# A change to a kernel

A Trainium2 kernel in raw Bass. Each change is traced through the code before it is run; then its result is given, and at the end why.

## The inputs

From the reference program:

~~~python
kernel_name = 'mk_adaln_ffn_d1_seqx_r8_3f3190'
~~~

The reference program's inputs, by name, type and shape:

~~~text
x: float32 [8, 256, 128]
cond_8: float32 [8, 8]
L0_cond_skill_gate: float32 [8, 128, 512]
L0_cond_skill_up: float32 [8, 128, 512]
L0_cond_skill_down: float32 [8, 512, 128]
L0_cond_shared_gate: float32 [128, 512]
L0_cond_shared_up: float32 [128, 512]
L0_cond_shared_down: float32 [512, 128]
L0_ffn_shared_w1: float32 [256, 128]
L0_ffn_shared_w2: float32 [128, 256]
L0_ffn_expert_w1: float32 [8, 256, 128]
L0_ffn_expert_w2: float32 [8, 128, 256]
L0_ffn_router_w: float32 [8, 128]
L0_ffn_ln_gamma: float32 [128]
L0_ffn_ln_beta: float32 [128]
~~~

## The kernel

This version passes the check below. Parts that the changes do not touch are left out, as marked.

~~~python
from contextlib import ExitStack
import concourse.bass as bass
from concourse import mybir
P = 128
ALU = mybir.AluOpType
ACT = mybir.ActivationFunctionType
F32 = mybir.dt.float32
F16 = mybir.dt.float16
U32 = mybir.dt.uint32
AX = mybir.AxisListType.X
WS = 256.0
LN_EPS = 1e-5
MIN_SCALE = 1e-5
def span(start, size):
    return slice(start, start + size) if isinstance(start, int) else bass.ds(start, size)
def moe_adaln_ffn(nc, x, cond, g_w, u_w, d_w, sg_w, su_w, sd_w, fs1, fs2, fe1, fe2, router, gamma, beta, out):
    B, S, D = x.shape
    E, _, I = g_w.shape
    NE, F, _ = fe1.shape
    assert (B, S, D, E, I, NE, F) == (8, 256, P, 8, 512, 8, 256)
    T = B * S
    BT = 2 * S
    NB = T // BT
    NT = BT // P
    NJ = S // P
    W = 3 * I
    SH = E
    NF = NE + 1
    FC = F // P
    K2 = 2
    DOWN_LAG = 3
    SHQ = 2 * B
    NQ = SHQ + 4 * B
    NG = 2
    GB = NB // NG
    GN = GB * NT
    GT = GN + NE - 1
    GU = -(-GT // 4)
    def unit_tiles(j):
        return min(4, GT - (j % GU) * 4)
    UNITS = ([("shared", n) for n in range(GB)] + [("tiles", j) for j in range(GU)]
             + [("shared", n) for n in range(GB, NB)] + [("tiles", j) for j in range(GU, NG * GU)])
    NU = len(UNITS)
    sorted_dram = [nc.dram_tensor(f"sorted_scratch{g}", (GT * P, D), F32, kind="Internal").ap() for g in range(NG)]
    routed_dram = [nc.dram_tensor(f"routed_scratch{g}", (GT * P, D), F32, kind="Internal").ap() for g in range(NG)]
    with ExitStack() as ctx:
        def sb(name, shape, dt=F32):
            return ctx.enter_context(nc.sbuf_tensor(name, shape, dt))
        def sem(name):
            return ctx.enter_context(nc.semaphore(name))
# ... lines 51 to 61 left out
        routerT = sb("routerT", [P, NE])
# ... lines 63 to 71 left out
        SH_SLOT = 4
        SLOTS = [3] + [e // 2 + 1 if e % 2 else e // 2 - 1 for e in range(1, E)]
        region = sb("region", [P, 5 * W])
        w16 = sb("w16", [P, (E + 1) * 2 * W], F16)
        w2q = region[:, 0:NF * F]
        tern1T = region[:, NF * F:NF * F + NF * F // 2].bitcast(F16)
        at = NF * F + NF * F // 2
        hx16 = [region[:, at + r * BT:at + (r + 1) * BT].bitcast(F16).rearrange("p (h t) -> p h t", h=2)
                for r in range(2)]
        at += 2 * BT
        s_sb = [region[:, at + r * BT:at + (r + 1) * BT] for r in range(4)]
        assert at + 4 * BT <= 5 * W
        f1_raw = sb("f1_raw", [P, NF * F])
        f2_raw = sb("f2_raw", [P, NF * F])
        scales = sb("scales", [P, NF * 3])
        sums = sb("sums", [P, NF * 3])
        halves = sb("halves", [P, 2, NF * 3])
        abs_junk = sb("abs_junk", [P, 2 * F], F16)
        above1 = sb("above1", [P, F], F16)
        below1 = sb("below1", [P, F], F16)
        above2 = sb("above2", [P, F])
        below2 = sb("below2", [P, F])
        tern1 = sb("tern1", [P, NF * F], F16)
        g_sb = sb("g_sb", [P, 2, 2 * S])
        a_sb = sb("a_sb", [P, 2, 2 * S])
        a16 = sb("a16", [P, 4, 2, 2 * S], F16)
        shared = sb("shared", [P, T])
        c_sb = sb("c_sb", [P, BT])
# ... lines 100 to 106 left out
        h_all = sb("h_all", [P, T])
# ... lines 108 to 132 left out
        def bank(name):
            return ctx.enter_context(nc.psum_tensor(name, [P, 512], F32))
# ... lines 135 to 137 left out
        ps_a = bank("ps_a")
        ps_b = bank("ps_b")
# ... lines 140 to 167 left out
        ahi_done = sem("ahi_done")
        alo_pool = sem("alo_pool")
        alo_dve = sem("alo_dve")
        down_done = sem("down_done")
# ... lines 172 to 177 left out
        norm_done = sem("norm_done")
        t2_done = sem("t2_done")
        h_done = sem("h_done")
        logits_done = sem("logits_done")
        lmax_done = sem("lmax_done")
        ldif_done = sem("ldif_done")
# ... lines 184 to 188 left out
        slots_ready = sem("slots_ready")
# ... lines 190 to 193 left out
        abs_done = sem("abs_done")
        thr_done = sem("thr_done")
        tstep = sem("tstep")
        tern_done = sem("tern_done")
        wq_done = sem("wq_done")
        tern_in = [sem("tern_in_shared"), sem("tern_in_routed")]
        w2t_done = sem("w2t_done")
        w2_done = sem("w2_done")
# ... lines 202 to 218 left out
        def w_cols(e, part, col):
            return span(e * (2 * W) + (part * W + col), P)
        def raw_cols(slot, part):
            return region[:, span(slot * W + part * I, I)]
        def raw_down(slot):
            return raw_cols(slot, 2).rearrange("p (c d) -> p c d", d=D)
        def w_hi(e, col, size):
            return span(e * (2 * W) + col, size)
        def w_lo(e, col, size):
            return span(e * (2 * W) + (W + col), size)
        def spread(ap, n):
            return ap.unsqueeze(2).broadcast_to([P, ap.shape[1], n])
        def over_rows(ap, n):
            return ap.unsqueeze(1).broadcast_to([P, n, ap.shape[1]])
        def alo_of(Q):
            return (alo_pool, Q + 1) if Q < SHQ else (alo_dve, Q - SHQ + 1)
        def shared_units(u):
            return sum(kind == "shared" for kind, _ in UNITS[:u])
        def tile_units(u):
            return sum(kind == "tiles" for kind, _ in UNITS[:u])
        def unit_rows(j):
            first = j % GU * 4 * P
            return slice(first, first + unit_tiles(j) * P)
        def z_parts(u):
            kind, at = UNITS[u]
            return 2 if kind == "shared" else -(-unit_tiles(at) // 2)
        def z_before(u):
            return 2 * u
        @block.sync
        def _(sp):
            def load_x(n):
                sp.dma_start(x_tok[:, n * BT:(n + 1) * BT].rearrange("p (b r) -> p b r", b=2),
                             x[2 * n:2 * n + 2].rearrange("b (p j) d -> p b (j d)", j=NJ)).then_inc(x_in[n], 16)
            def load_expert(e):
                slot, done = SLOTS[e], expert_in[e % 2]
                if e >= 2:
                    sp.wait_ge(done, 48 * (e // 2))
                users = [at for at in range(e) if SLOTS[at] == slot]
                if slot == SH_SLOT or users:
                    sp.wait_ge(wlo_done, max(users[-1] + 2, 3) if users else 1)
                sp.dma_start(raw_cols(slot, 0), g_w[e]).then_inc(done, 16)
                sp.dma_start(raw_cols(slot, 1), u_w[e]).then_inc(done, 16)
                sp.dma_start(raw_down(slot), d_w[e].rearrange("(c p) d -> p c d", p=P)).then_inc(done, 16)
# ... lines 262 to 272 left out
            for e in range(2, E):
                load_expert(e)
                if e == 3:
                    sp.dma_start(f1_raw[:, 0:F].rearrange("p (c d) -> p c d", d=D),
                                 fs1.rearrange("(c p) d -> p c d", p=P)).then_inc(ffn_in, 16)
                    sp.dma_start(f2_raw[:, 0:F], fs2).then_inc(ffn_in, 16)
                if e == 4:
                    sp.dma_start(f1_raw[:, F:].rearrange("p (c d) -> p c d", d=D),
# ... lines 281 to 289 left out
            for f in range(NF):
                sp.wait_ge(tern_done, f + 1)
                for c in range(FC):
                    cols = slice(f * F + c * P, f * F + (c + 1) * P)
                    sp.dma_start(tern1T[:, cols], tern1[:, cols], transpose=True).then_inc(tern_in[f > 0], 16)
            for j in range(NG * GU):
                g, n = j // GU, unit_tiles(j)
# ... lines 297 to 307 left out
        def _(pe):
# ... lines 309 to 324 left out
            def down(Q, e):
                if Q < SHQ:
                    batch, first, final = Q // 2, Q % 2 == 0, Q % 2 == 1
                    if first and batch >= 2:
                        pe.wait_ge(out_taken, batch - 1)
                    if Q == 0:
                        pe.wait_ge(wlo_done, 1)
                else:
                    batch, first, final = (Q - SHQ) // 4, Q % 4 == 0, Q % 4 == 3
                    if first:
                        pe.wait_ge(out_taken, B + batch - 1)
                alo, count = alo_of(Q)
                pe.wait_ge(alo, count)
                dst = ps_out[batch % 2][:, 0:S]
                for m in range(2):
                    col = 2 * I + (2 * (Q % 2) + m) * P
                    hi, lo = (a16[:, Q % 4, part, m * S:(m + 1) * S] for part in range(2))
                    pe.matmul(dst, w16[:, w_cols(e, 0, col)], hi, start=first and m == 0, stop=False)
                    pe.matmul(dst, w16[:, w_cols(e, 0, col)], lo, start=False, stop=False)
                    last = pe.matmul(dst, w16[:, w_cols(e, 1, col)], hi, start=False, stop=final and m == 1)
                last.then_inc(down_done, 1)
            def x_transpose(n):
                pe.wait_ge(x_in[n], 16)
                if n >= 2:
                    pe.wait_ge(xlo_done, n - 1)
                for t in range(NT):
                    last = pe.transpose(x_bank[n][:, t * P:(t + 1) * P],
                                        x_tok[:, (n * NT + t) * P:(n * NT + t + 1) * P], ident[:, :])
                last.then_inc(xt_done, 1)
            def to_tokens(n):
                pe.wait_ge(out_taken, B + 2 * n + 2)
                if n >= 1:
                    pe.wait_ge(ldif_done, n)
                for t in range(NT):
                    last = pe.transpose(ps_a[:, t * P:(t + 1) * P], c_sb[:, t * P:(t + 1) * P], ident[:, :])
                last.then_inc(t1_done, 1)
            def to_features(n, bank_free, count):
                pe.wait_ge(norm_done, n + 1)
                pe.wait_ge(bank_free, count)
                for t in range(NT):
                    last = pe.transpose(ps_b[:, t * P:(t + 1) * P], norm[:, n * NT + t, :], ident[:, :])
                last.then_inc(t2_done, 1)
            def logits(n):
                pe.wait_ge(h_done, n + 1)
                for t in range(NT):
                    cols = slice((n * NT + t) * P, (n * NT + t + 1) * P)
                    last = pe.matmul(ps_a[:, t * NE:(t + 1) * NE], h_all[:, cols], routerT[:, :],
                                     start=True, stop=True)
                last.then_inc(logits_done, 1)
            def second_weights(k, bank_free, count):
                pe.wait_ge(bank_free, count)
                for f in range(2 * k, min(2 * k + 2, NF)):
                    pe.wait_ge(wq_done, f + 1)
                    for c in range(FC):
                        last = pe.transpose(ps_b[:, (f % 2) * F + c * P:(f % 2) * F + (c + 1) * P],
                                            f2_raw[:, f * F + c * P:f * F + (c + 1) * P], ident[:, :])
                last.then_inc(w2t_done, 1)
            def ranks(g, bank_):
                pe.wait_ge(chosen_done, GB * (g + 1))
                wide = (GN + 1) * NE
                picks = chosen_e[:, g, :, :].rearrange("p t e -> p (t e)")
                pe.matmul(bank_[:, 0:wide], earlier[:, :], picks, start=True, stop=False)
                for s in range(1, GN + 1):
                    last = pe.matmul(bank_[:, s * NE:wide], ones[:, :], picks[:, 0:wide - s * NE], start=False,
                                     stop=s == GN)
                last.then_inc(rank_done, 1)
            def chosen(m):
                at = (m // 2) * 8 + m % 2
                return pe.value_load(top_i[0:1, at:at + 1], min_val=0, max_val=E - 1)
# ... lines 394 to 404 left out
            pe.wait_ge(small_in, 48)
            pe.transpose(ps_b[:, 0:NE], router_sb[:, :], ident[0:NE, 0:NE]).then_inc(rt_ready, 1)
            pe.wait_ge(pick, 2 * B)
            pe.wait_ge(wlo_done, E + 1)
            experts += [chosen(0)] * 2
            for Q in range(SHQ, NQ):
                i, q = divmod(Q - SHQ, 8)
                gate_up(Q, experts[Q])
                if Q % 2 == 1 and Q < NQ - 1:
                    experts += [chosen((Q - SHQ) // 2 + 1)] * 2
                if i >= 2 and q == 0:
                    to_features(i - 2, w2_done, i - 1)
                if i >= 2 and q == 2:
                    logits(i - 2)
                if (i, q) == (1, 2):
                    second_weights(0, rt_copied, 1)
                if (i, q) == (2, 3):
                    second_weights(1, h_done, 1)
                if i >= 1 and q == 4:
                    to_tokens(i - 1)
                if (i, q) == (3, 5):
                    pe.wait_ge(h_done, 2)
                    ranks(0, ps_b)
                if (i, q) == (3, 7):
                    second_weights(2, slots_ready, 1)
                down(Q - DOWN_LAG, experts[Q - DOWN_LAG])
            def sorted_T(j):
                pe.wait_ge(hs_in[j % 2], 16 * (j // 2 + 1))
                if j >= 2:
                    pe.wait_ge(ht_taken, j - 1)
                else:
                    pe.wait_ge(out_taken, 2 * B - 1 + j)
                for t in range(unit_tiles(j)):
                    last = pe.transpose(ps_hT[j % 2][:, t * P:(t + 1) * P], hs_sb[j % 2][:, t, :], ident[:, :])
                last.then_inc(ht_done, 1)
            def expert_of(j, t):
                at = j % GU * 4 + t
                return pe.value_load(tile_e[0:1, j // GU, at:at + 1], min_val=1, max_val=NE)
            tile_experts = {}
            def first_layer(u):
                kind, at = UNITS[u]
                pe.wait_ge(hx_done, u + 1)
                if kind == "tiles":
                    pe.wait_ge(tiles_ready, at // GU + 1)
                    tile_experts[u] = [expert_of(at, t) for t in range(unit_tiles(at))]
                if kind == "shared":
                    pe.wait_ge(tern_in[0], 16 * FC)
                else:
                    pe.wait_ge(tern_in[1], 16 * FC * NE)
                for k in range(2):
                    if u == 0:
                        pe.wait_ge((gelu_done, prod_done)[k], NQ - 1)
                    else:
                        pe.wait_ge(silu_done, z_before(u) + k - 1)
                    if kind == "shared":
                        w = tern1T[:, k * P:(k + 1) * P]
                        for part in range(2):
                            last = pe.matmul(ps_z[k][:, :], w, hx16[u % 2][:, part, :], start=part == 0, stop=part == 1)
                    else:
                        for t in range(2 * k, min(2 * k + 2, unit_tiles(at))):
                            for c in range(FC):
                                w = tern1T[:, bass.ds(tile_experts[u][t] * F + c * P, P)]
                                col = (t % 2) * F + c * P
                                for part in range(2):
                                    last = pe.matmul(ps_z[k][:, col:col + P], w,
                                                     hx16[u % 2][:, part, t * P:(t + 1) * P],
                                                     start=part == 0, stop=part == 1)
                    last.then_inc(z_done, 1)
            def second_layer(u):
                kind, at = UNITS[u]
                pe.wait_ge(w2_done, 1 if u < GB else 5)
                if u < 2:
                    pe.wait_ge((gelu_done, prod_done)[u], NQ)
                elif UNITS[u - 2][0] == "shared":
                    pe.wait_ge(base_done, shared_units(u - 1))
                else:
                    pe.wait_ge(y_copied, tile_units(u - 1))
                pe.wait_ge(silu_done, z_before(u) + 2)
                for t in range(NT if kind == "shared" else unit_tiles(at)):
                    for c in range(FC):
                        if kind == "shared":
                            s = s_sb[(2 * u + c) % 4][:, t * P:(t + 1) * P]
                            w = w2q[:, c * P:(c + 1) * P]
                        else:
                            col = (t % 2) * F + c * P
                            s = s_sb[(2 * u + t // 2) % 4][:, col:col + P]
                            w = w2q[:, bass.ds(tile_experts[u][t] * F + c * P, P)]
                        last = pe.matmul(ps_y[u % 2][:, t * P:(t + 1) * P], s, w, start=c == 0, stop=c == FC - 1)
                last.then_inc(y_done, 1)
            first_layer(0)
            down(NQ - 3, experts[NQ - 3])
            down(NQ - 2, experts[NQ - 2])
            to_features(2, w2_done, 3)
            first_layer(1)
            down(NQ - 1, experts[NQ - 1])
            second_layer(0)
            logits(2)
            second_weights(3, h_done, 3)
            sorted_T(0)
            second_layer(1)
            to_tokens(3)
            second_weights(4, w2_done, 4)
            sorted_T(1)
            first_layer(2)
            sorted_T(2)
            to_features(3, w2_done, 5)
            first_layer(3)
            second_layer(2)
            logits(3)
            sorted_T(3)
            first_layer(4)
            second_layer(3)
            pe.wait_ge(ldif_done, 4)
            ranks(1, ps_a)
            first_layer(5)
            second_layer(4)
            first_layer(6)
            second_layer(5)
            first_layer(7)
            second_layer(6)
            sorted_T(4)
            second_layer(7)
# ... lines 527 to 538 left out
        def _(act):
# ... lines 540 to 544 left out
            def shared_hi(part):
                act.wait_ge(shared_in[part], 16)
                act.activation(w16[:, w_hi(SH, part * I, I)], raw_cols(SH_SLOT, part), ACT.Copy,
                               scale=WS).then_inc(whi_done, 1)
            def x_hi(n):
                act.wait_ge(xt_done, n + 1)
                act.activation(x16[:, 0, n * BT:(n + 1) * BT], x_bank[n][:, :], ACT.Copy).then_inc(xhi_done, 1)
            def expert_hi(e, slot, part, done, loads):
                act.wait_ge(expert_in[done], loads)
                act.activation(w16[:, w_hi(e, part * I, I)], raw_cols(slot, part), ACT.Copy,
                               scale=WS).then_inc(whi_done, 1)
            def gelu(Q):
                act.wait_ge(gate_done, Q + 1)
                if Q >= 2:
                    act.wait_ge(prod_done, Q - 1)
                act.activation(g_sb[:, Q % 2, :], ps_gate[Q % 2][:, :], ACT.Gelu_apprx_tanh,
                               scale=1.0 / WS).then_inc(gelu_done, 1)
            def act_part_hi(Q):
                act.wait_ge(prod_done, Q + 1)
                if Q >= 4:
                    act.wait_ge(down_done, Q - 3)
                act.activation(a16[:, Q % 4, 0, :], a_sb[:, Q % 2, :], ACT.Copy).then_inc(ahi_done, 1)
            shared_hi(0)
            x_hi(0)
# ... lines 569 to 590 left out
            def abs_sums(f):
                if f >= 1:
                    act.wait_ge(abs_done, f)
                for c in range(FC):
                    act.activation(abs_junk[:, c * P:(c + 1) * P], f1_raw[:, (f * FC + c) * P:(f * FC + c + 1) * P],
                                   ACT.Abs, scale=1.0 / D, accum_out=sums[:, 3 * f + c:3 * f + c + 1])
                act.activation(abs_junk[:, F:2 * F], f2_raw[:, f * F:(f + 1) * F], ACT.Abs, scale=1.0 / F,
                               accum_out=sums[:, 3 * f + FC:3 * f + FC + 1]).then_inc(abs_done, 1)
            def second_weights(k):
                cols = slice(2 * k * F, min(2 * k + 2, NF) * F)
                act.wait_ge(w2t_done, k + 1)
                act.activation(w2q[:, cols], ps_b[:, 0:cols.stop - cols.start], ACT.Copy).then_inc(w2_done, 1)
            def normalise(n):
                act.wait_ge(rstd_done, n + 1)
                for t in range(NT):
                    last = act.activation(norm[:, n * NT + t, :], ps_a[:, t * P:(t + 1) * P], ACT.Identity,
                                          bias=shift[:, t:t + 1], scale=rstd[:, t:t + 1])
                last.then_inc(norm_done, 1)
            def features(n):
                act.wait_ge(t2_done, n + 1)
                act.activation(h_all[:, n * BT:(n + 1) * BT], ps_b[:, :], ACT.Identity, bias=beta_sb[:, :],
                               scale=gamma_sb[:, :]).then_inc(h_done, 1)
            act.wait_ge(small_in, 48)
            act.wait_ge(ffn_in, 64)
            act.wait_ge(rt_ready, 1)
            act.activation(routerT[:, :], ps_b[:, 0:NE], ACT.Copy).then_inc(rt_copied, 1)
            abs_sums(0)
            for Q in range(SHQ, NQ):
                i, q = divmod(Q - SHQ, 8)
                gelu(Q)
                act_part_hi(Q - 1)
                if i == 0 and q in (1, 3, 5):
                    abs_sums(q // 2 + 1)
                if i == 1 and q in (1, 3, 7):
                    abs_sums((4, 5, None, 6)[q // 2])
                if i == 2 and q in (1, 3):
                    abs_sums(7 + q // 2)
                if (i, q) == (1, 2):
                    second_weights(0)
                if (i, q) == (2, 3):
                    second_weights(1)
                if (i, q) == (3, 7):
                    second_weights(2)
                if i >= 1 and q == 6:
                    normalise(i - 1)
                if i >= 2 and q == 0:
                    features(i - 2)
            def sorted_features(j):
                n = unit_tiles(j) * P
                act.wait_ge(ht_done, j + 1)
                if j >= 2:
                    act.wait_ge(hx_done, UNITS.index(("tiles", j - 2)) + 1)
                act.activation(hsT[j % 2][:, 0:n], ps_hT[j % 2][:, 0:n], ACT.Identity, bias=beta_sb[:, :],
                               scale=gamma_sb[:, :]).then_inc(ht_taken, 1)
            def expert_of(j, t):
                at = j % GU * 4 + t
                return act.value_load(tile_e[0:1, j // GU, at:at + 1], min_val=1, max_val=NE)
            def silu(u):
                kind, at = UNITS[u]
                if u >= 2:
                    act.wait_ge(y_done, u - 1)
                if kind == "tiles":
                    act.wait_ge(tiles_ready, at // GU + 1)
                    of = [expert_of(at, t) for t in range(unit_tiles(at))]
                for k in range(2):
                    act.wait_ge(z_done, z_before(u) + k + 1)
                    if kind == "shared":
                        last = act.activation(s_sb[(2 * u + k) % 4][:, :], ps_z[k][:, :], ACT.Silu,
                                              scale=scales[:, k:k + 1])
                    else:
                        for t in range(2 * k, min(2 * k + 2, unit_tiles(at))):
                            for c in range(FC):
                                col = (t % 2) * F + c * P
                                last = act.activation(s_sb[(2 * u + k) % 4][:, col:col + P], ps_z[k][:, col:col + P],
                                                      ACT.Silu, scale=scales[:, bass.ds(of[t] * 3 + c, 1)])
                    last.then_inc(silu_done, 1)
            def store_routed(u):
# ... lines 668 to 673 left out
                               ACT.Copy).then_inc(y_copied, 1)
                act.wait_ge(y_copied, j + 1)
                act.dma_start(routed_dram[j // GU][unit_rows(j)].rearrange("(i p) d -> p i d", p=P),
                              y_sb[j % 2][:, 0:n, :]).then_inc(y_stored[j % 2], 16)
            act_part_hi(NQ - 1)
            act.wait_ge(thr_done, NF)
            silu(0)
            features(2)
            silu(1)
            second_weights(3)
            sorted_features(0)
            normalise(3)
            second_weights(4)
            sorted_features(1)
            silu(2)
            sorted_features(2)
            features(3)
            silu(3)
            store_routed(2)
# ... lines 693 to 696 left out
            store_routed(4)
            act.wait_ge(ldif_done, NB)
            act.activation(lth[:, :, :], ldif[:, :, :], ACT.Tanh, scale=0.5).then_inc(gate_tanh, 1)
            silu(6)
# ... lines 701 to 715 left out
        def _(dve):
            def weight_lo(e, slot, part):
                return dve.scalar_tensor_tensor(out=w16[:, w_lo(e, part * I, I)], in0=raw_cols(slot, part),
                                                scalar=WS, in1=w16[:, w_hi(e, part * I, I)],
                                                op0=ALU.mult, op1=ALU.subtract)
            def x_lo(n):
                dve.wait_ge(xhi_done, n + 1)
                dve.tensor_tensor(x16[:, 1, n * BT:(n + 1) * BT], x_bank[n][:, :], x16[:, 0, n * BT:(n + 1) * BT],
                                  ALU.subtract).then_inc(xlo_done, 1)
            for part in range(2):
                dve.wait_ge(whi_done, part + 1)
# ... lines 727 to 731 left out
            for b in range(B):
                dve.max(top_v[:, b, :], cond_sb[:, b, :]).then_inc(pick, 1)
                dve.wait_ge(pick, 2 * b + 1)
                dve.max_index(top_i[:, b * 8:(b + 1) * 8], top_v[:, b, :], cond_sb[:, b, :]).then_inc(pick, 1)
            dve.tensor_tensor(top_d[:, :], top_v[:, :, 1], top_v[:, :, 0], ALU.subtract).then_inc(pick, 1)
            def product(Q, weight):
                dve.wait_ge(gelu_done, Q + 1)
                dve.wait_ge(gu_done, Q + 1)
                if Q >= 2:
                    alo, count = alo_of(Q - 2)
                    dve.wait_ge(alo, count)
                dve.scalar_tensor_tensor(out=a_sb[:, Q % 2, :], in0=g_sb[:, Q % 2, :], scalar=weight,
                                         in1=ps_up[Q % 2][:, :], op0=ALU.mult, op1=ALU.mult).then_inc(prod_done, 1)
            def act_part_lo(Q):
                dve.wait_ge(ahi_done, Q + 1)
                dve.wait_ge(down_done, Q - 3)
                dve.tensor_tensor(a16[:, Q % 4, 1, :], a_sb[:, Q % 2, :], a16[:, Q % 4, 0, :],
                                  ALU.subtract).then_inc(alo_dve, 1)
            def take_shared(b):
                dve.wait_ge(down_done, 2 * b + 2)
                dve.tensor_scalar(shared[:, b * S:(b + 1) * S], ps_out[b % 2][:, 0:S], 1.0 / (WS * WS), None,
                                  ALU.mult).then_inc(out_taken, 1)
            for Q in range(SHQ):
                i, q = divmod(Q, 4)
# ... lines 756 to 785 left out
            def take_batch(b):
                n = b // 2
                dve.wait_ge(down_done, SHQ + 4 * b + 4)
                if b % 2 == 0 and n >= 1:
                    dve.wait_ge(t1_done, n)
                dve.scalar_tensor_tensor(out=c_sb[:, (b % 2) * S:(b % 2 + 1) * S], in0=ps_out[b % 2][:, 0:S],
                                         scalar=1.0 / (WS * WS), in1=shared[:, b * S:(b + 1) * S],
                                         op0=ALU.mult, op1=ALU.add).then_inc(out_taken, 1)
            def statistics(n):
                dve.wait_ge(t1_done, n + 1)
                for t in range(NT):
                    last = dve.bn_stats(stats[:, t, :], ps_a[:, t * P:(t + 1) * P])
                last.then_inc(stats_done, 1)
                dve.wait_ge(stats_done, 2 * n + 1)
                for t in range(NT):
                    last = dve.bn_aggr(mean_var[:, t, :], stats[:, t, :])
                last.then_inc(stats_done, 1)
                dve.wait_ge(stats_done, 2 * n + 2)
                if n >= 1:
                    dve.wait_ge(rstd_done, n)
                dve.tensor_scalar(var_e[:, :], mean_var[:, :, 1], LN_EPS, None, ALU.add)
                dve.tensor_scalar(neg_mean[:, :], mean_var[:, :, 0], -1.0, None, ALU.mult).then_inc(var_done, 1)
            def choose(n):
                g, at = divmod(n, GB)
                lg = ps_a[:, 0:NT * NE].rearrange("p (t e) -> p t e", e=NE)
                mine = ldif[:, n * NT:(n + 1) * NT, :]
                dve.wait_ge(logits_done, n + 1)
                dve.tensor_reduce(lmax[:, :], lg, AX, ALU.max).then_inc(lmax_done, 1)
                dve.wait_ge(lmax_done, n + 1)
                dve.tensor_tensor(mine, lg, spread(lmax[:, :], NE), ALU.subtract).then_inc(ldif_done, 1)
                dve.wait_ge(ldif_done, n + 1)
                dve.scalar_tensor_tensor(out=score[:, :, :], in0=mine, scalar=0.0, in1=rank_desc[:, :, :],
                                         op0=ALU.is_ge, op1=ALU.mult).then_inc(score_done, 1)
                dve.wait_ge(score_done, n + 1)
                dve.tensor_reduce(smax[:, :], score[:, :, :], AX, ALU.max).then_inc(smax_done, 1)
                dve.wait_ge(smax_done, n + 1)
                dve.tensor_tensor(chosen_e[:, g, at * NT:(at + 1) * NT, :], score[:, :, :], spread(smax[:, :], NE),
                                  ALU.is_equal).then_inc(chosen_done, 1)
            SS = 8
            def sort(g, bank_):
                picks = chosen_e[:, g, 0:GN, :]
                rank = bank_[:, 0:GN * NE].rearrange("p (t e) -> p t e", e=NE)
                count = bank_[:, GN * NE:(GN + 1) * NE]
                dve.wait_ge(sort_const, 1)
                dve.wait_ge(rank_done, g + 1)
                dve.tensor_tensor(over[:, :, :], spread(count, GN), tile_start[:, :, :], ALU.is_gt).then_inc(sstep, 1)
                dve.wait_ge(sstep, SS * g + 1)
                dve.tensor_reduce(n_tiles[:, :], over[:, :, :], AX, ALU.add).then_inc(sstep, 1)
                dve.wait_ge(sstep, SS * g + 2)
                dve.tensor_tensor(n_below[:, :, :], over_rows(n_tiles[:, :], NE), below_e[:, :, :],
                                  ALU.mult).then_inc(sstep, 1)
                dve.wait_ge(sstep, SS * g + 3)
                dve.tensor_reduce(first_tile[:, :], n_below[:, :, :], AX, ALU.add).then_inc(sstep, 1)
                dve.wait_ge(sstep, SS * g + 4)
                dve.tensor_tensor(end_tile[:, :], first_tile[:, :], n_tiles[:, :], ALU.add)
                dve.scalar_tensor_tensor(out=place[:, :, :], in0=over_rows(first_tile[:, :], GN), scalar=float(P),
                                         in1=rank, op0=ALU.mult, op1=ALU.add).then_inc(sstep, 1)
                dve.wait_ge(sstep, SS * g + 5)
                dve.tensor_tensor(place[:, :, :], place[:, :, :], picks, ALU.mult).then_inc(sstep, 1)
                dve.wait_ge(sstep, SS * g + 6)
                dve.tensor_tensor(past[:, :, :], tile_no[:, :, :], over_rows(end_tile[:, :], GT), ALU.is_ge)
                dve.tensor_reduce(slot_f[:, :], place[:, :, :], AX, ALU.add).then_inc(sstep, 1)
                dve.wait_ge(sstep, SS * g + 7)
                dve.tensor_scalar(slot_u[:, g, :], slot_f[:, :], 0.0, None,
                                  ALU.add).then_inc(slots_ready, 1)
                dve.tensor_reduce(tile_f[:, :], past[:, :, :], AX, ALU.add).then_inc(sstep, 1)
                dve.wait_ge(sstep, SS * g + 8)
                dve.tensor_scalar(tile_e[:, g, :], tile_f[:, :], float(NE - 1), 1.0, ALU.min,
                                  ALU.add).then_inc(tiles_ready, 1)
            def split(u):
                kind, at = UNITS[u]
                dst = hx16[u % 2]
                if kind == "shared":
                    n, src = BT, h_all[:, at * BT:(at + 1) * BT]
                    dve.wait_ge(h_done, at + 1)
                else:
                    n = unit_tiles(at) * P
                    src = hsT[at % 2][:, 0:n]
                    dve.wait_ge(ht_taken, at + 1)
                if u >= 2:
                    dve.wait_ge(z_done, z_before(u - 1))
                dve.tensor_copy(dst[:, 0, 0:n], src).then_inc(hx_hi, 1)
                dve.wait_ge(hx_hi, u + 1)
                dve.tensor_tensor(dst[:, 1, 0:n], src, dst[:, 0, 0:n], ALU.subtract).then_inc(hx_done, 1)
            def add_shared(u):
                n = UNITS[u][1]
                mine = x_tok[:, n * BT:(n + 1) * BT]
                dve.wait_ge(y_done, u + 1)
                dve.tensor_tensor(mine, ps_y[u % 2][:, :], mine, ALU.add).then_inc(base_done, 1)
            dve.wait_ge(pick, 2 * B + 2)
            for Q in range(SHQ, NQ):
                i, q = divmod(Q - SHQ, 8)
                b = (Q - SHQ) // 4
                product(Q, mix_w[:, 2 * b + q // 2 % 2:2 * b + q // 2 % 2 + 1])
                if Q > SHQ:
                    act_part_lo(Q - 1)
                if Q in (SHQ + 1, SHQ + 3):
                    take_shared(B - 2 + (Q - SHQ) // 2)
                if i >= 2 and q == 2:
                    choose(i - 2)
                if i >= 1 and q == 2:
                    take_batch(2 * i - 1)
                if i >= 1 and q == 5:
                    statistics(i - 1)
                if (i, q) == (3, 6):
                    sort(0, ps_b)
                if (i, q) == (2, 6):
                    split(0)
                if (i, q) == (3, 1):
                    split(1)
                if q == 7:
                    take_batch(2 * i)
            act_part_lo(NQ - 1)
            take_batch(B - 1)
            choose(2)
            add_shared(0)
            statistics(3)
            split(2)
            split(3)
            add_shared(1)
            split(4)
            choose(3)
            split(5)
            sort(1, ps_a)
            split(6)
            split(7)
            dve.wait_ge(gate_tanh, 1)
            dve.tensor_scalar(lden[:, :, :], lth[:, :, :], -1.0, 1.0, ALU.mult, ALU.add).then_inc(gstep, 1)
            dve.wait_ge(gstep, 1)
            dve.reciprocal(lden[:, :, :], lden[:, :, :]).then_inc(gstep, 1)
            dve.wait_ge(gstep, 2)
            dve.scalar_tensor_tensor(out=lex[:, :, :], in0=lth[:, :, :], scalar=1.0, in1=lden[:, :, :],
                                     op0=ALU.add, op1=ALU.mult).then_inc(gstep, 1)
            dve.wait_ge(gstep, 3)
            dve.tensor_reduce(lsum[:, :], lex[:, :, :], AX, ALU.add).then_inc(gstep, 1)
            dve.wait_ge(gstep, 4)
            dve.reciprocal(prob[:, :], lsum[:, :]).then_inc(prob_done, 1)
            def finish(n):
                dve.wait_ge(base_done, NB)
                dve.wait_ge(prob_done, 1)
                dve.wait_ge(gathered[n // GB], 16 * GN)
                for t in range(n * NT, (n + 1) * NT):
                    mine = x_tok[:, t * P:(t + 1) * P]
                    last = dve.scalar_tensor_tensor(out=mine, in0=routed[:, t, :], scalar=prob[:, t:t + 1], in1=mine,
                                                    op0=ALU.mult, op1=ALU.add)
                last.then_inc(out_ready, 1)
# ... lines 932 to 940 left out
        def _(pool):
# ... lines 942 to 956 left out
                      allow_small_or_imprecise_dtypes=True)
            pool.wait_ge(const_step, 5)
            pool.affine_select(out=earlier[:, :], in_=ones[:, :], compare_op=ALU.is_gt, fill=0.0, base=0,
                               pattern=[[1, P]], channel_multiplier=-1)
            pool.affine_select(out=below_e[:, :, :], in_=below_e[:, :, :], compare_op=ALU.is_gt, fill=0.0, base=0,
                               pattern=[[1, NE], [-1, NE]], channel_multiplier=0).then_inc(sort_const, 1)
            pool.wait_ge(expert_in[0], 48)
            pool.tensor_scalar(w16[:, w_hi(0, 0, W)], region[:, SLOTS[0] * W:(SLOTS[0] + 1) * W], WS, None,
                               ALU.mult).then_inc(e0_hi, 1)
            for Q in range(SHQ):
                pool.wait_ge(ahi_done, Q + 1)
                if Q >= 4:
                    pool.wait_ge(down_done, Q - 3)
                pool.tensor_tensor(a16[:, Q % 4, 1, :], a_sb[:, Q % 2, :], a16[:, Q % 4, 0, :],
                                   ALU.subtract).then_inc(alo_pool, 1)
            def round_first(f):
                all3 = slice(3 * f, 3 * f + 3)
                pool.wait_ge(abs_done, f + 1)
                pool.tensor_scalar(scales[:, all3], sums[:, all3], MIN_SCALE, None, ALU.max).then_inc(tstep, 1)
                pool.wait_ge(tstep, 3 * f + 1)
                for sign in range(2):
                    last = pool.tensor_scalar(halves[:, sign, all3], scales[:, all3], 0.5 - sign, None, ALU.mult)
                last.then_inc(thr_done, 1)
                pool.wait_ge(thr_done, f + 1)
                for sign, (dst, op) in enumerate(((above1, ALU.is_gt), (below1, ALU.is_lt))):
                    for c in range(FC):
                        cols = slice(f * F + c * P, f * F + (c + 1) * P)
                        last = pool.tensor_scalar(dst[:, c * P:(c + 1) * P], f1_raw[:, cols],
                                                  halves[:, sign, 3 * f + c:3 * f + c + 1], None, op)
                last.then_inc(tstep, 1)
                pool.wait_ge(tstep, 3 * f + 2)
                pool.tensor_tensor(tern1[:, f * F:(f + 1) * F], above1[:, :], below1[:, :],
                                   ALU.subtract).then_inc(tern_done, 1)
                pool.wait_ge(tern_done, f + 1)
            def round_second(f):
                two = slice(3 * f + FC, 3 * f + 3)
                f2 = f2_raw[:, f * F:(f + 1) * F]
                for sign, (dst, op) in enumerate(((above2, ALU.is_gt), (below2, ALU.is_lt))):
                    last = pool.tensor_scalar(dst[:, :], f2, halves[:, sign, two], scales[:, two], op, ALU.mult)
                last.then_inc(tstep, 1)
                pool.wait_ge(tstep, 3 * f + 3)
                pool.tensor_tensor(f2, above2[:, :], below2[:, :], ALU.subtract).then_inc(wq_done, 1)
                pool.wait_ge(wq_done, f + 1)
            def deviation(n):
                pool.wait_ge(var_done, n + 1)
                if n >= 1:
                    pool.wait_ge(norm_done, n)
                pool.tensor_tensor(rstd[:, :], var_e[:, :], neg_half[:, :], ALU.pow).then_inc(pow_done, 1)
                pool.wait_ge(pow_done, n + 1)
                pool.tensor_tensor(shift[:, :], neg_mean[:, :], rstd[:, :], ALU.mult).then_inc(rstd_done, 1)
                pool.wait_ge(rstd_done, n + 1)
            def scatter(g):
                pool.wait_ge(slots_ready, g + 1)
                pool.wait_ge(norm_done, GB * (g + 1))
                pool.wait_ge(cleared, 16 * NG)
                for t in range(GN):
                    pool.indirect_dma_start(out=sorted_dram[g],
                                            out_offset=bass.IndirectOffsetOnAxis(ap=slot_u[:, g, t:t + 1], axis=0),
                                            in_=norm[:, g * GN + t, :], in_offset=None).then_inc(scattered[g], 16)
            def gather(g):
                last = (g + 1) * GU - 1
                pool.wait_ge(y_stored[last % 2], 16 * (last // 2 + 1))
                pool.wait_ge(y_stored[(last - 1) % 2], 16 * ((last - 1) // 2 + 1))
                for t in range(GN):
                    pool.indirect_dma_start(out=routed[:, g * GN + t, :], out_offset=None, in_=routed_dram[g],
                                            in_offset=bass.IndirectOffsetOnAxis(ap=slot_u[:, g, t:t + 1], axis=0)
                                            ).then_inc(gathered[g], 16)
            for f in range(NF):
                round_first(f)
                if f in (3, 5, 7):
                    deviation((f - 3) // 2)
                round_second(f)
            scatter(0)
            deviation(3)
            scatter(1)
            gather(0)
            gather(1)
_INS = ["x", "cond_8", "L0_cond_skill_gate", "L0_cond_skill_up", "L0_cond_skill_down", "L0_cond_shared_gate",
        "L0_cond_shared_up", "L0_cond_shared_down", "L0_ffn_shared_w1", "L0_ffn_shared_w2", "L0_ffn_expert_w1",
        "L0_ffn_expert_w2", "L0_ffn_router_w", "L0_ffn_ln_gamma", "L0_ffn_ln_beta"]
def kernel(**inputs):
# ... lines 1038 to 1042 left out
    for name in _INS:
        a = np.ascontiguousarray(inputs[name])
        arrays[f"in_{name}"] = a
        args.append(nc.dram_tensor(f"in_{name}", a.shape, mybir.dt.from_np(a.dtype), kind="ExternalInput").ap())
    out = nc.dram_tensor("out", arrays["in_x"].shape, F32, kind="ExternalOutput").ap()
# ... lines 1048 to 1051 left out
~~~

## The check

Each version is built for the chip and then run in the instruction-level simulator with its race detector on. The run must end, and the outputs must be finite and agree with the reference within bounds. A version can fail by a data race, a semaphore race, a deadlock, NaN or inf, wrong values, a read of memory that it has not written, or a refusal by the build. The simulator fills memory that was never written with NaN and refuses most reads of bytes that still belong to an earlier tile.

## Change 1, to the kernel above

~~~diff
--- before.py
+++ after.py
@@ -31,6 +31,7 @@
     DOWN_LAG = 3
     SHQ = 2 * B
     NQ = SHQ + 4 * B
+    LO_POOL = NQ - 4
     NG = 2
     GB = NB // NG
     GN = GB * NT
@@ -87,7 +88,6 @@
         sums = sb("sums", [P, NF * 3])
         halves = sb("halves", [P, 2, NF * 3])
         abs_junk = sb("abs_junk", [P, 2 * F], F16)
-        above1 = sb("above1", [P, F], F16)
         below1 = sb("below1", [P, F], F16)
         above2 = sb("above2", [P, F])
         below2 = sb("below2", [P, F])
@@ -231,7 +231,7 @@
         def over_rows(ap, n):
             return ap.unsqueeze(1).broadcast_to([P, n, ap.shape[1]])
         def alo_of(Q):
-            return (alo_pool, Q + 1) if Q < SHQ else (alo_dve, Q - SHQ + 1)
+            return (alo_pool, Q + 1) if Q < LO_POOL else (alo_dve, Q - LO_POOL + 1)
         def shared_units(u):
             return sum(kind == "shared" for kind, _ in UNITS[:u])
         def tile_units(u):
@@ -413,7 +413,7 @@
                 if Q % 2 == 1 and Q < NQ - 1:
                     experts += [chosen((Q - SHQ) // 2 + 1)] * 2
                 if i >= 2 and q == 0:
-                    to_features(i - 2, w2_done, i - 1)
+                    to_features(i - 2, w2_done, 2 * i - 3)
                 if i >= 2 and q == 2:
                     logits(i - 2)
                 if (i, q) == (1, 2):
@@ -422,11 +422,13 @@
                     second_weights(1, h_done, 1)
                 if i >= 1 and q == 4:
                     to_tokens(i - 1)
+                if (i, q) == (2, 5):
+                    second_weights(2, w2_done, 2)
+                if (i, q) == (3, 2):
+                    second_weights(3, h_done, 2)
                 if (i, q) == (3, 5):
-                    pe.wait_ge(h_done, 2)
+                    pe.wait_ge(w2_done, 4)
                     ranks(0, ps_b)
-                if (i, q) == (3, 7):
-                    second_weights(2, slots_ready, 1)
                 down(Q - DOWN_LAG, experts[Q - DOWN_LAG])
             def sorted_T(j):
                 pe.wait_ge(hs_in[j % 2], 16 * (j // 2 + 1))
@@ -494,16 +496,15 @@
             first_layer(0)
             down(NQ - 3, experts[NQ - 3])
             down(NQ - 2, experts[NQ - 2])
-            to_features(2, w2_done, 3)
+            to_features(2, slots_ready, 1)
             first_layer(1)
             down(NQ - 1, experts[NQ - 1])
             second_layer(0)
             logits(2)
-            second_weights(3, h_done, 3)
             sorted_T(0)
             second_layer(1)
             to_tokens(3)
-            second_weights(4, w2_done, 4)
+            second_weights(4, h_done, 3)
             sorted_T(1)
             first_layer(2)
             sorted_T(2)
@@ -629,8 +630,10 @@
                     second_weights(0)
                 if (i, q) == (2, 3):
                     second_weights(1)
-                if (i, q) == (3, 7):
+                if (i, q) == (2, 5):
                     second_weights(2)
+                if (i, q) == (3, 2):
+                    second_weights(3)
                 if i >= 1 and q == 6:
                     normalise(i - 1)
                 if i >= 2 and q == 0:
@@ -680,7 +683,6 @@
             silu(0)
             features(2)
             silu(1)
-            second_weights(3)
             sorted_features(0)
             normalise(3)
             second_weights(4)
@@ -872,12 +874,46 @@
                 mine = x_tok[:, n * BT:(n + 1) * BT]
                 dve.wait_ge(y_done, u + 1)
                 dve.tensor_tensor(mine, ps_y[u % 2][:, :], mine, ALU.add).then_inc(base_done, 1)
+            def thresholds(f):
+                all3 = slice(3 * f, 3 * f + 3)
+                dve.wait_ge(abs_done, f + 1)
+                dve.tensor_scalar(scales[:, all3], sums[:, all3], MIN_SCALE, None, ALU.max).then_inc(tstep, 1)
+                dve.wait_ge(tstep, 3 * f + 1)
+                for sign in range(2):
+                    last = dve.tensor_scalar(halves[:, sign, all3], scales[:, all3], 0.5 - sign, None, ALU.mult)
+                last.then_inc(thr_done, 1)
+                dve.wait_ge(thr_done, f + 1)
+            def round_first(f):
+                thresholds(f)
+                for c in range(FC):
+                    last = dve.tensor_scalar(below1[:, c * P:(c + 1) * P],
+                                             f1_raw[:, f * F + c * P:f * F + (c + 1) * P],
+                                             halves[:, 1, 3 * f + c:3 * f + c + 1], None, ALU.is_lt)
+                last.then_inc(tstep, 1)
+                dve.wait_ge(tstep, 3 * f + 2)
+                for c in range(FC):
+                    cols = slice(f * F + c * P, f * F + (c + 1) * P)
+                    last = dve.scalar_tensor_tensor(out=tern1[:, cols], in0=f1_raw[:, cols],
+                                                    scalar=halves[:, 0, 3 * f + c:3 * f + c + 1],
+                                                    in1=below1[:, c * P:(c + 1) * P], op0=ALU.is_gt, op1=ALU.subtract)
+                last.then_inc(tern_done, 1)
+                dve.wait_ge(tern_done, f + 1)
+            def round_second(f):
+                two = slice(3 * f + FC, 3 * f + 3)
+                f2 = f2_raw[:, f * F:(f + 1) * F]
+                for sign, (dst, op) in enumerate(((above2, ALU.is_gt), (below2, ALU.is_lt))):
+                    last = dve.tensor_scalar(dst[:, :], f2, halves[:, sign, two], scales[:, two], op, ALU.mult)
+                last.then_inc(tstep, 1)
+                dve.wait_ge(tstep, 3 * f + 3)
+                dve.tensor_tensor(f2, above2[:, :], below2[:, :], ALU.subtract).then_inc(wq_done, 1)
+                dve.wait_ge(wq_done, f + 1)
+            pieces = [(0, q) for q in range(2, 8)] + [(i, q) for i in (1, 2) for q in (0, 1, 3, 4, 6, 7)]
             dve.wait_ge(pick, 2 * B + 2)
             for Q in range(SHQ, NQ):
                 i, q = divmod(Q - SHQ, 8)
                 b = (Q - SHQ) // 4
                 product(Q, mix_w[:, 2 * b + q // 2 % 2:2 * b + q // 2 % 2 + 1])
-                if Q > SHQ:
+                if Q > LO_POOL:
                     act_part_lo(Q - 1)
                 if Q in (SHQ + 1, SHQ + 3):
                     take_shared(B - 2 + (Q - SHQ) // 2)
@@ -895,6 +931,9 @@
                     split(1)
                 if q == 7:
                     take_batch(2 * i)
+                if (i, q) in pieces:
+                    f, second = divmod(pieces.index((i, q)), 2)
+                    (round_second if second else round_first)(f)
             act_part_lo(NQ - 1)
             take_batch(B - 1)
             choose(2)
@@ -963,40 +1002,6 @@
             pool.wait_ge(expert_in[0], 48)
             pool.tensor_scalar(w16[:, w_hi(0, 0, W)], region[:, SLOTS[0] * W:(SLOTS[0] + 1) * W], WS, None,
                                ALU.mult).then_inc(e0_hi, 1)
-            for Q in range(SHQ):
-                pool.wait_ge(ahi_done, Q + 1)
-                if Q >= 4:
-                    pool.wait_ge(down_done, Q - 3)
-                pool.tensor_tensor(a16[:, Q % 4, 1, :], a_sb[:, Q % 2, :], a16[:, Q % 4, 0, :],
-                                   ALU.subtract).then_inc(alo_pool, 1)
-            def round_first(f):
-                all3 = slice(3 * f, 3 * f + 3)
-                pool.wait_ge(abs_done, f + 1)
-                pool.tensor_scalar(scales[:, all3], sums[:, all3], MIN_SCALE, None, ALU.max).then_inc(tstep, 1)
-                pool.wait_ge(tstep, 3 * f + 1)
-                for sign in range(2):
-                    last = pool.tensor_scalar(halves[:, sign, all3], scales[:, all3], 0.5 - sign, None, ALU.mult)
-                last.then_inc(thr_done, 1)
-                pool.wait_ge(thr_done, f + 1)
-                for sign, (dst, op) in enumerate(((above1, ALU.is_gt), (below1, ALU.is_lt))):
-                    for c in range(FC):
-                        cols = slice(f * F + c * P, f * F + (c + 1) * P)
-                        last = pool.tensor_scalar(dst[:, c * P:(c + 1) * P], f1_raw[:, cols],
-                                                  halves[:, sign, 3 * f + c:3 * f + c + 1], None, op)
-                last.then_inc(tstep, 1)
-                pool.wait_ge(tstep, 3 * f + 2)
-                pool.tensor_tensor(tern1[:, f * F:(f + 1) * F], above1[:, :], below1[:, :],
-                                   ALU.subtract).then_inc(tern_done, 1)
-                pool.wait_ge(tern_done, f + 1)
-            def round_second(f):
-                two = slice(3 * f + FC, 3 * f + 3)
-                f2 = f2_raw[:, f * F:(f + 1) * F]
-                for sign, (dst, op) in enumerate(((above2, ALU.is_gt), (below2, ALU.is_lt))):
-                    last = pool.tensor_scalar(dst[:, :], f2, halves[:, sign, two], scales[:, two], op, ALU.mult)
-                last.then_inc(tstep, 1)
-                pool.wait_ge(tstep, 3 * f + 3)
-                pool.tensor_tensor(f2, above2[:, :], below2[:, :], ALU.subtract).then_inc(wq_done, 1)
-                pool.wait_ge(wq_done, f + 1)
             def deviation(n):
                 pool.wait_ge(var_done, n + 1)
                 if n >= 1:
@@ -1021,11 +1026,16 @@
                     pool.indirect_dma_start(out=routed[:, g * GN + t, :], out_offset=None, in_=routed_dram[g],
                                             in_offset=bass.IndirectOffsetOnAxis(ap=slot_u[:, g, t:t + 1], axis=0)
                                             ).then_inc(gathered[g], 16)
-            for f in range(NF):
-                round_first(f)
-                if f in (3, 5, 7):
-                    deviation((f - 3) // 2)
-                round_second(f)
+            for Q in range(LO_POOL):
+                i, q = divmod(Q - SHQ, 8)
+                pool.wait_ge(ahi_done, Q + 1)
+                if Q >= 4:
+                    pool.wait_ge(down_done, Q - 3)
+                pool.tensor_tensor(a16[:, Q % 4, 1, :], a_sb[:, Q % 2, :], a16[:, Q % 4, 0, :],
+                                   ALU.subtract).then_inc(alo_pool, 1)
+                if i in (1, 2) and q == 6:
+                    deviation(i - 1)
+            deviation(2)
             scatter(0)
             deviation(3)
             scatter(1)
~~~

### Trace

1. The diff, hunk by hunk.
 - `LO_POOL = NQ - 4`: B=8 gives SHQ=16, NQ=48, LO_POOL=44.
 - `above1` leaves SBUF.
 - `alo_of` switches from `alo_pool` to `alo_dve` at 44 instead of 16.
 - PE loop: the `to_features` count becomes `2 * i - 3`; `second_weights(2)` moves to (2,5) and `second_weights(3)` to (3,2); `ranks(0, ps_b)` waits `w2_done` 4. All touch PSUM bank `ps_b`.
 - PE tail: `to_features(2, slots_ready, 1)`; `second_weights(3)` goes; `second_weights(4, h_done, 3)`.
 - ACT: `second_weights(2)` at (2,5), `second_weights(3)` at (3,2), removed from the tail.
 - DVE: `thresholds`, `round_first`, `round_second` and `pieces`; `act_part_lo` only for `Q > LO_POOL`.
 - Pool: the rounding goes; the low-part loop runs over `range(LO_POOL)` with `deviation` inside it, then `deviation(2)`.

2. Low-part counts. Pool makes parts 0..43, one `alo_pool` each. DVE's `if Q > LO_POOL: act_part_lo(Q - 1)` makes 44, 45, 46 at Q=45..47, and the tail makes 47. `alo_of(43)` is (alo_pool, 44) and `alo_of(44)` is (alo_dve, 1), `alo_of(47)` is (alo_dve, 4). Each semaphore has one incrementing engine. Could `product(Q)` overwrite `a_sb` under the Pool's read? It waits `alo_of(Q - 2)`; Q=45 waits alo_pool 44, which is part 43. Closed. The a16 slot Q%4 is guarded by `pool.wait_ge(down_done, Q - 3)`.

3. DVE rounding. `pieces` has 6 + 6 + 6 = 18 entries: f=0..2 in i=0, f=3..5 in i=1, f=6..8 in i=2. `tstep` grows by three per f: thresholds 3f+1, `below1` 3f+2, `above2`/`below2` 3f+3. The waits name these same values, and only DVE increments. `halves` is waited on through `thr_done` before its use as a scalar, which the Trainium skill requires even on one Vector queue. `below1` is written before `tern1` reads it, with the wait 3f+2 between. Its next overwrite follows `dve.wait_ge(tern_done, f + 1)`.

4. Arithmetic and operands. `is_gt` minus `below1` gives +1, 0 or -1, the old `above1 - below1`. All operands are SBUF, full partitions; `two` is one column wide (3f+2). No reader of `above1` remains in the printed lines.

5. Does DVE wait for sums that ACT makes later? Piece f=0 is at (0,2) and `abs_sums(0)` precedes ACT's loop. f=3 at (1,0) against `abs_sums(3)` at (0,5); f=4 at (1,3) against (1,1); f=6 at (2,0) against (1,7); f=8 at (2,6) against (2,3). Each sum is in an earlier trip. Nothing cyclic there.

6. Bank `ps_b`, in PE order from the router on: router; sw0 (`rt_copied`); features 0 (`w2_done` 1); sw1 (`h_done` 1); sw2 (`w2_done` 2); features 1 (`w2_done` 3); sw3 (`h_done` 2); ranks (`w2_done` 4); features 2 (`slots_ready` 1); sw4 (`h_done` 3); features 3 (`w2_done` 5). Each waits for the previous tenant's evacuation. Does `slots_ready` come after the sort's last `ps_b` read? The read of `rank` is in the `place` instruction at `sstep` 5, and `slots_ready` follows the wait for 7. Closed. ACT evacuates in the same sequence. `wq_done` for sw2 needs 6, made at (1,7); sw3 needs 8, made at (2,4).

7. Pool's `deviation` placement. In the new loop the lines are, in order,
 `pool.wait_ge(ahi_done, Q + 1)`,
 the subtract with `alo_pool`, then
 `if i in (1, 2) and q == 6: deviation(i - 1)`.
 For Q=0, divmod(-16, 8) is (-2, 0), harmless. For (1,6), Q = 16 + 8 + 6 = 30. So the Pool runs part 30 first, which needs `ahi_done` 31, and only afterwards `deviation(0)`, which alone raises `rstd_done` to 1.

8. Which ACT trip makes `ahi_done` 31? ACT's loop does `gelu(Q)`, then `act_part_hi(Q - 1)`, one increment each. Its first trip, Q=16, does part 15, so the left-out earlier lines account for 0..14 and the count after trip Q is Q. That agrees with `pool.wait_ge(ahi_done, Q + 1)` meaning part Q, used for Q<16 in the passing code. Trip 30 therefore ends its part work at `ahi_done` 30; part 30 belongs to trip 31.

9. What lies between those two on ACT? In trip Q=30, (i,q) = (1,6), after `act_part_hi(29)` comes
 `if i >= 1 and q == 6: normalise(i - 1)`,
 which is `normalise(0)` and opens with `act.wait_ge(rstd_done, n + 1)`, that is `rstd_done` ≥ 1. ACT cannot go to trip 31 until it is met, since each engine has one instruction stream and a blocked wait stops those behind it.

10. The cycle: ACT in trip 30 waits `rstd_done` 1; Pool gives that after part 30; Pool waits `ahi_done` 31 for part 30; ACT gives 31 in trip 31. Does any other printed line break it? `rstd_done` is incremented only in `deviation`, and `ahi_done` only in `act_part_hi`. The old Pool ran `deviation(0)` after `round_first(3)`, whose inputs ACT produced by (0,5), so it did not depend on part 30; and the old DVE made part 30. The removed block carried that freedom away.

11. Is Q=30 actually reached? `deviation(0)` itself would need `var_done` 1, from `statistics(0)` at DVE (1,5), after `to_tokens(0)` at PE (1,4); both lie ahead of the block. PE `second_weights(0)` at (1,2) needs `wq_done` 2, from DVE (0,5), and ACT evacuates it at (1,2). `down(Q)` up to 27 needs Pool parts that precede 30. Nothing printed stops an earlier trip. `gate_up` is partly left out, so its waits are not judged.

12. Who starves next? PE's `down(30)` needs alo_pool 31, DVE's `product(32)` needs the same part, and SP's tern transposes stop at the last tern made. (2,6) with `deviation(1)` at Q=38 and `normalise(1)` repeats the pattern, but is never reached.

13. Any fault met earlier? The tern DMA into `tern1T` overwrites region columns 2304..3455, raw expert slots 1 and 2. DVE's `tern_done` follows its own earlier `weight_lo` work in stream order, and those reads follow ACT's high parts. The SP lines between are left out. No printed race shows before trip 30. Space shrinks, so the build has no space reason to refuse.

14. Weighing: the counts, the bank tenancy and the rounding close. The Pool and ACT order at Q=30 does not depend on timing: each holds what the other waits for on every schedule. The forecast is a hang at trip 30, with ACT in `normalise(0)` and Pool before low part 30.

Verdict before the run: it deadlocks (chance of passing: 3 in 100).

### Result

The version deadlocked.

~~~text
DeadlockException: Deadlock detected!
simulate(): machine quiescent with 9 timeline(s) still parked — deadlock:
  Core 0: ACT waits for PL, PL waits for ACT.
  Core 0: ACT is stuck at I-5411 (Activation, kernel.py:607): rstd_done (Sem139) is 0 and must be >= 1. PL I-7211 (TensorTensor, kernel.py:1011) would add 1, but comes 3 instructions after I-7206, where PL is stuck; 3 more instructions would add to it.
  Core 0: PL is stuck at I-7206 (EventSemaphore, just before kernel.py:1034): ahi_done (Sem130) is 30 and must be >= 31. ACT I-5420 (Activation, kernel.py:567) would add 1, but comes 7 instructions after I-5411, where ACT is stuck; 17 more instructions would add to it.
  Core 0: SP is stuck at I-122 (DmaTransposeAnt, kernel.py:294): tern_done (Sem161) is 6 and must be >= 7. DVE I-6736 (TensorScalarPtr, kernel.py:896) would add 1, but comes 16 instructions after I-6712, where DVE is stuck; 2 more instructions would add to it.
  Core 0: PE is stuck at I-2090 (EventSemaphore, just before kernel.py:365): norm_done (Sem140) is 0 and must be >= 1. ACT I-5414 (Activation, kernel.py:607) would add 1, but comes 3 instructions after I-5411, where ACT is stuck; 3 more instructions would add to it.
  Core 0: DVE is stuck at I-6712 (EventSemaphore, just before kernel.py:745): gelu_done (Sem128) is 31 and must be >= 32. ACT I-
~~~

## Trying a fix

Steps 7 to 10 found it: ACT I-5411 needs `rstd_done` 1, while PL I-7206 sits before part 30 at `ahi_done` 30 of 31. `deviation(i - 1)` must follow part 29 (37 for the second), so `q == 5` mends both trips; the message is cut.

~~~diff
--- before.py
+++ after.py
@@ -1034,5 +1034,5 @@
                 pool.tensor_tensor(a16[:, Q % 4, 1, :], a_sb[:, Q % 2, :], a16[:, Q % 4, 0, :],
                                    ALU.subtract).then_inc(alo_pool, 1)
-                if i in (1, 2) and q == 6:
+                if i in (1, 2) and q == 5:
                     deviation(i - 1)
             deviation(2)
~~~

Part 29 needs `ahi_done` 30, which ACT gives in trip 30 before `normalise(0)`. `deviation(0)` then needs `var_done` from DVE trip 29, whose product needs only part 27. Trip 38 closes likewise, and `deviation(2)` after part 43 precedes `normalise(2)` at trip 46. The risk is a fault in the unreached `ps_b` order or the left-out waits; the printed counts close, so a pass is likely. Chance of passing: 88 in 100.

The patched version passed the check.

The run confirms that the cycle is gone and that the untested `ps_b` order also passes; the patched version was not run on a chip. The patch cures the fault and gives up no printed overlap, since ACT already held part 30 behind `normalise(0)`. Calling `deviation` at `q == 6` before the `ahi_done` wait would give the same order. "must follow part 29" is too strict: the call must come before the wait for part 30, and as far as the printed lines show it need only follow part 27 (35 for the second). "needs only part 27" holds of the low parts alone: `product(29)` also waits for `gelu_done` and `gu_done`.

## Why change 1 failed

A helper behind an in-order wait must not produce what the engine that ends that wait needs first. The passing kernel kept the two apart: its Pool made low parts for Q<16 and DVE made the rest. A chip would hang too: the code's waits form the cycle, each engine has its own instruction stream, and the Trainium skill's page on debugging hangs names an unsatisfiable set of waits as a cause.

The trace in hindsight. Steps 7 to 10 decided it. Step 12 is false on who stops where: "Who starves next? PE's `down(30)` needs alo_pool 31, DVE's `product(32)`". PE stops earlier, in trip 32, in `to_features(0)` on `norm_done` 1, while `down(30)` is in trip 33; DVE stops at `product(31)` on `gelu_done` 32. The message confirms step 12's SP claim: `tern_done` is 6, from pieces f=0 to 5. Step 11 calls `gate_up` partly left out, but none of its body is printed, only its calls; the first run shows that trip 30 is reached. Step 8 inferred parts 0..14 from left-out lines, and the count of 30 bears it out. Step 13 could not judge the left-out SP lines; the patched version's pass shows no race there under the check. The same pass bears out step 6's order of `ps_b`, which the first run did not reach the end of.

To carry over. When work moves onto an engine's in-order loop, check for each helper placed after a wait in that loop whether the engine that raises that semaphore to the awaited count first waits, directly or through another engine, for what the helper produces.
